# A change to a kernel

A Trainium2 kernel in Tile for eight cores. Each change is traced through the code before it is run; then its result is given, and at the end why.

## The reference

~~~python
import numpy as np
import jax
import jax.numpy as jnp
def _softmax(x, axis=-1):
    return jax.nn.softmax(x, axis=axis)
def _gelu(x):
    return jax.nn.gelu(x, approximate=True)
def _silu(x):
    return jax.nn.silu(x)
def _sigmoid(x):
    return jax.nn.sigmoid(x)
def _layernorm(x, axis=-1, eps=1e-05):
    m = jnp.mean(x, axis=axis, keepdims=True)
    v = jnp.var(x, axis=axis, keepdims=True)
    return (x - m) / jnp.sqrt(v + eps)
def _scatter_add(tgt, idx, src, axis=0):
    return tgt.at[idx].add(src)
def _segment_sum(src, seg, n):
    return jax.ops.segment_sum(src, seg, n)
kernel_name = 'mk_prb_d1_jaxref_r8_6be1d0'
def setup_float32(seed: int=0):
    np.random.seed(seed)
    _w = jnp.asarray
    def _L0_attn_setup():
        import jax, jax.numpy as jnp
        import numpy as np
        import math
        HIDDEN = 128
        HEADS = 16
        HEAD_DIM = HIDDEN // HEADS
        B, S = (2, 256)
        def _xavier(key, shape):
            fan_in, fan_out = (shape[1], shape[0])
            limit = math.sqrt(6.0 / (fan_in + fan_out))
            return jax.random.uniform(key, shape, jnp.float32, -limit, limit)
        key = jax.random.key(0)
        ks = jax.random.split(key, 5)
        x = jax.random.normal(ks[0], (B, S, HIDDEN), jnp.float32)
        Wq = _xavier(ks[1], (HIDDEN, HIDDEN))
        Wk = _xavier(ks[2], (HIDDEN, HIDDEN))
        Wv = _xavier(ks[3], (HIDDEN, HIDDEN))
        Wo = _xavier(ks[4], (HIDDEN, HIDDEN))
        bq = jnp.zeros((HIDDEN,), jnp.float32)
        bk = jnp.zeros((HIDDEN,), jnp.float32)
        bv = jnp.zeros((HIDDEN,), jnp.float32)
        bo = jnp.zeros((HIDDEN,), jnp.float32)
        return {'x': x, 'Wq': Wq, 'bq': bq, 'Wk': Wk, 'bk': bk, 'Wv': Wv, 'bv': bv, 'Wo': Wo, 'bo': bo}
    _L0_attn_in = _L0_attn_setup()
    def _L0_ffn_setup():
        import jax, jax.numpy as jnp
        import numpy as np
        key = jax.random.key(0)
        k1, k2, k3 = jax.random.split(key, 3)
        B, T, D, E = (4, 256, 128, 8)
        x = jax.random.normal(k1, (B, T, D), dtype=jnp.float32)
        gate_w = jax.random.normal(k2, (E, D), dtype=jnp.float32) * (1.0 / np.sqrt(D))
        bound = float(np.sqrt(6.0 / (D + D)))
        We = jax.random.uniform(k3, (E, D, D), dtype=jnp.float32, minval=-bound, maxval=bound)
        return {'x': x, 'gate_w': gate_w, 'We': We}
    _L0_ffn_in = _L0_ffn_setup()
    _d = {'L0_attn_x': _L0_attn_in['x'], 'L0_attn_Wq': _L0_attn_in['Wq'], 'L0_attn_bq': _L0_attn_in['bq'], 'L0_attn_Wk': _L0_attn_in['Wk'], 'L0_attn_bk': _L0_attn_in['bk'], 'L0_attn_Wv': _L0_attn_in['Wv'], 'L0_attn_bv': _L0_attn_in['bv'], 'L0_attn_Wo': _L0_attn_in['Wo'], 'L0_attn_bo': _L0_attn_in['bo'], 'L0_ffn_gate_w': _L0_ffn_in['gate_w'], 'L0_ffn_We': _L0_ffn_in['We']}
    _x0 = _d['L0_attn_x']
    _d['L0_attn_x'] = jax.random.normal(jax.random.fold_in(jax.random.key(0), 1), (32, 256, 128), dtype=_x0.dtype)
    del _x0
    return _d
def reference_float32(L0_attn_x, L0_attn_Wq, L0_attn_bq, L0_attn_Wk, L0_attn_bk, L0_attn_Wv, L0_attn_bv, L0_attn_Wo, L0_attn_bo, L0_ffn_gate_w, L0_ffn_We):
    def _L0_attn_ref(x, Wq, bq, Wk, bk, Wv, bv, Wo, bo):
        import jax, jax.numpy as jnp
        import numpy as np
        import math
        HIDDEN = 128
        HEADS = 16
        HEAD_DIM = HIDDEN // HEADS
        B, S = (2, 256)
        def _xavier(key, shape):
            fan_in, fan_out = (shape[1], shape[0])
            limit = math.sqrt(6.0 / (fan_in + fan_out))
            return jax.random.uniform(key, shape, jnp.float32, -limit, limit)
        b, s, d = x.shape
        h, hd = (HEADS, HEAD_DIM)
        q = (x @ Wq.T + bq).reshape(b, s, h, hd).transpose(0, 2, 1, 3)
        k = (x @ Wk.T + bk).reshape(b, s, h, hd).transpose(0, 2, 1, 3)
        v = (x @ Wv.T + bv).reshape(b, s, h, hd).transpose(0, 2, 1, 3)
        scores = jnp.einsum('bhqd,bhkd->bhqk', q, k) / math.sqrt(hd)
        causal = jnp.tril(jnp.ones((s, s), bool))
        scores = jnp.where(causal, scores, -jnp.inf)
        attn = jax.nn.softmax(scores, axis=-1)
        out = jnp.einsum('bhqk,bhkd->bhqd', attn, v)
        out = out.transpose(0, 2, 1, 3).reshape(b, s, d)
        return out @ Wo.T + bo
    def _L0_ffn_ref(x, gate_w, We):
        import jax, jax.numpy as jnp
        import numpy as np
        top_k = 2
        logits = jnp.einsum('btd,ed->bte', x, gate_w)
        top_val, top_idx = jax.lax.top_k(logits, top_k)
        top_w = jax.nn.softmax(top_val, axis=-1)
        y_all = jnp.einsum('btd,edm->btem', x, We)
        x_experts = jnp.take_along_axis(y_all, top_idx[..., None], axis=2)
        out = jnp.sum(x_experts * top_w[..., None], axis=2)
        return out
    x = L0_attn_x
    xn = _layernorm(x, axis=-1)
    x = x + _L0_attn_ref(xn, L0_attn_Wq, L0_attn_bq, L0_attn_Wk, L0_attn_bk, L0_attn_Wv, L0_attn_bv, L0_attn_Wo, L0_attn_bo) + _L0_ffn_ref(xn, L0_ffn_gate_w, L0_ffn_We)
    return x
_drawn_inputs = setup_float32
def setup_float32(seed=0):
    import zlib
    import numpy as np
    out = dict(_drawn_inputs(seed))
    spreads = {'L0_attn_bq': (0.0, 0.582),
     'L0_attn_bk': (0.0, 0.8),
     'L0_attn_bv': (0.0, 0.1),
     'L0_attn_bo': (0.0, 0.1)}
    factors = {}
    for name, (base, spread) in spreads.items():
        noise = np.random.default_rng([zlib.crc32(name.encode()), seed]).standard_normal(out[name].shape)
        drawn = base * np.exp(spread * noise) if base else spread * noise
        out[name] = jnp.asarray(drawn.astype(out[name].dtype))
    for name, factor in factors.items():
        out[name] = (out[name] * factor).astype(out[name].dtype)
    return out
def setup_inputs():
    return {k: jnp.asarray(v).astype(jnp.bfloat16) for k, v in setup_float32(0).items()}
def reference(**inputs):
    out = reference_float32(**{k: v.astype(jnp.float32) for k, v in inputs.items()})
    return jax.tree.map(lambda v: v.astype(jnp.bfloat16), out)
~~~

## The kernel

This version passes the check below.

~~~python
import numpy as np
import ml_dtypes
from concourse import mybir
import concourse.bass as bass
from concourse.libnrt import (
    PhysicalAddress,
    get_dma_mask_from_physical,
    logical_to_physical_core_id,
)
BF = mybir.dt.bfloat16
F32 = mybir.dt.float32
AF = mybir.ActivationFunctionType
OP = mybir.AluOpType
AX = mybir.AxisListType
NEG = -1e30
LIMIT = 80.0
def input_shard_spec():
    return {"L0_attn_x": (("core_a", "core_b", "hbm"), None, None)}
def bc(ap, axis, n):
    ap = ap.unsqueeze(axis)
    shape = list(ap.shape)
    shape[axis] = n
    return ap.to_broadcast(shape)
def constants():
    p = np.arange(128)
    ident = np.eye(128)
    r = p % 32
    col = np.arange(128)
    maskl = (r[:, None] == (col % 32)[None, :]).astype(np.float64)
    nat = 2 * (r % 16) + r // 16
    maskr = np.where(nat[:, None] > nat[None, 0:32], NEG, 0.0)
    maskp = np.zeros((128, 384))
    for c in (0, 96, 160, 192, 288, 352):
        maskp[:, c:c + 32] = maskr
    kmask = ((p[:, None] % 32) // 8 == np.arange(128)[None, :] // 32).astype(np.float64)
    vmask = (p[:, None] // 32 == np.arange(4)[None, :]).astype(np.float64)
    selbo = np.zeros((128, 128))
    selbo[8, :] = 1.0
    ones = np.ones((128, 128))
    hind = (p[:, None] // 8 == np.arange(16)[None, :]).astype(np.float64)
    parts = dict(ident=ident, maskl=maskl, maskr=maskr, maskp=maskp, kmask=kmask,
                 vmask=vmask, selbo=selbo, ones=ones, hind=hind)
    off, o = {}, 0
    for k, v in parts.items():
        off[k] = (o, o + v.shape[1])
        o += v.shape[1]
    blob = np.concatenate(list(parts.values()), axis=1).astype(ml_dtypes.bfloat16)
    c = np.arange(256)
    tok = 32 * (c // 32) + 2 * (c % 16) + (c % 32) // 16
    causal = np.where(tok[None, :] > tok[:, None], NEG, 0.0).reshape(2, 128, 256).transpose(1, 0, 2)
    return blob, off, np.ascontiguousarray(causal.reshape(128, 512)).astype(ml_dtypes.bfloat16)
PARTS = [
    [(0, 0, 0, 256), (256, 1, 128, 128)],
    [(0, 2, 128, 128), (128, 3, 128, 128), (256, 4, 128, 128)],
    [(0, 1, 32, 96), (96, 2, 64, 64), (160, 3, 96, 32), (192, 5, 160, 96), (288, 6, 192, 64), (352, 7, 224, 32)],
]
USES = [[(0, 0), (0, 1), (1, 1)], [(2, 1), (3, 1), (4, 1)], [(1, 0), (2, 0), (3, 0), (5, 1), (6, 1), (7, 1)]]
def kernel(tc, ins, outs):
    nc = tc.nc
    x = ins["L0_attn_x"]
    out = outs[0]
    blob, off, causal = constants()
    blob_d = nc.inline_tensor(blob.view(np.uint8), name="cblob").bitcast(BF)
    causal_d = nc.inline_tensor(causal.view(np.uint8), name="ccausal").bitcast(BF)
    NB = blob.shape[1]
    scale = float(1.0 / np.sqrt(8.0))
    nc.scalar.preload_act_table_set("natural_log_exp_and_others")
    wscr = nc.dram_tensor("wscr", [64, 128], BF)
    with tc.sbuf_pool(name="sb", bufs=1) as sb, tc.sbuf_pool(name="eb", bufs=6) as eb, \
            tc.psum_pool(name="ps", bufs=1) as ps:
        def T(shape, dt, name):
            return sb.tile(shape, dt, name=name)
        xt = T([128, 4, 2, 128], BF, "xt")
        cb = T([128, NB], BF, "cb")
        rows = T([9, 128], BF, "rows")
        w4 = T([128, 4, 128], BF, "w4")
        we = T([128, 8, 128], BF, "we")
        C = {k: cb[:, a:b] for k, (a, b) in off.items()}
        bcol = T([128, 4], BF, "bcol")
        def xload(b0, b1):
            nc.sync.dma_start(out=xt[:, b0:b1].rearrange("p b t d -> p b (t d)"),
                              in_=x[b0:b1].rearrange("b (p t) d -> p b (t d)", t=2))
        def wload(i, n):
            nc.sync.dma_start(out=w4[:, i], in_=ins["L0_attn_" + n][:, :])
        def loads():
            for i, n in enumerate(["bq", "bk"]):
                nc.gpsimd.dma_start(out=bcol[:, i:i + 1], in_=ins["L0_attn_" + n][:].unsqueeze(1))
            xload(0, 1)
            nc.sync.dma_start(out=cb[:], in_=blob_d[:, :])
            wload(1, "Wk")
            wload(0, "Wq")
            xload(1, 4)
            wload(2, "Wv")
            nc.sync.dma_start(out=rows[0:8, :], in_=ins["L0_ffn_gate_w"][:, :])
            wload(3, "Wo")
            nc.sync.dma_start(out=we[:], in_=ins["L0_ffn_We"][:, :, :].rearrange("e d m -> d e m"))
            nc.sync.dma_start(out=causal_s[:].rearrange("p a b -> p (a b)"), in_=causal_d[:, :])
            nc.gpsimd.dma_start(out=bcol[:, 2:3], in_=ins["L0_attn_bv"][:].unsqueeze(1))
            nc.gpsimd.dma_start(out=rows[8:9, :], in_=ins["L0_attn_bo"][:].unsqueeze(0))
        SA = ps.tile([128, 3, 512], F32, name="SA")
        SB = ps.tile([128, 2, 512], F32, name="SB")
        AVt = ps.tile([128, 512], F32, name="AV")
        AV = AVt[:, 0:288].rearrange("p (t s j e) -> p t s j e", t=2, s=4, j=4)
        MI = ps.tile([128, 512], F32, name="MI")
        FV = ps.tile([128, 512], F32, name="FV")
        MIb = MI[:].bitcast(BF).rearrange("p (a b) -> p a b", b=128)
        FVb = FV[:].bitcast(BF).rearrange("p (a b) -> p a b", b=128)
        SBb = SB[:].rearrange("p a b -> p (a b)").bitcast(BF).rearrange("p (a b) -> p a b", b=128)
        stats = T([128, 8, 6], F32, "stats")
        mv = T([128, 8, 2], F32, "mv")
        lnv = T([128, 8], F32, "lnv")
        rstd = T([128, 8], F32, "rstd")
        nm = T([128, 8], F32, "nm")
        epsc = T([128, 1], F32, "epsc")
        xn = T([128, 8, 128], BF, "xn")
        xT = T([128, 8, 128], BF, "xT")
        xnT = T([128, 4, 8, 2, 16], BF, "xnT")
        wT = T([128, 4, 128], BF, "wT")
        gT = T([128, 8], BF, "gT")
        gc = T([128, 8], F32, "gc")
        ghl = T([128, 16], BF, "ghl")
        bT = T([128, 4], F32, "bT")
        bqs = T([128, 1], F32, "bqs")
        bvb = T([128, 128], BF, "bvb")
        QT = T([128, 4, 256], BF, "QT")
        KT = T([128, 4, 8, 32], BF, "KT")
        Kz = T([128, 4, 8, 128], BF, "Kz")
        Vc = T([128, 4, 32, 9], BF, "Vc")
        Vx = T([128, 4, 32, 4, 9], BF, "Vx")
        vm = T([128, 4], F32, "vm")
        at = T([128, 4, 2, 128], BF, "at")
        attnT = T([128, 4, 256], BF, "attnT")
        rec = T([128, 4, 2, 16], F32, "rec")
        xc = T([128, 4, 256], F32, "xc")
        cbc = T([128, 128], F32, "cbc")
        wbt = T([128, 8, 8, 128], BF, "wbt")
        xs = T([128, 8, 8, 128], BF, "xs")
        yo = T([128, 4, 256], BF, "yo")
        recv = T([128, 8, 4, 256], BF, "recv")
        causal_s = T([128, 2, 256], BF, "causal_s")
        mq = T([128, 2], F32, "mq")
        mk = T([128, 2], F32, "mk")
        pm = T([128, 2], BF, "pm")
        tot = T([128, 2, 2, 16], F32, "tot")
        ts = T([128, 1], F32, "ts")
        hsel = T([128, 16], F32, "hsel")
        hb = T([1, 17], F32, "hb")
        okf = T([1, 1], mybir.dt.int32, "okf")
        mm = nc.tensor.matmul
        def bound_k(b):
            nc.vector.tensor_reduce(mk[:, b - 2:b - 1], KT[:, b].rearrange("d k p -> d (k p)"), AX.X, OP.max,
                                    apply_absolute_value=True)
        def bound_q(b):
            nc.vector.tensor_reduce(mq[:, b - 2:b - 1], QT[:, b], AX.X, OP.max, apply_absolute_value=True)
        def bound_sum():
            nc.vector.tensor_reduce(ts[:], tot[:].rearrange("p b t h -> p (b t h)"), AX.X, OP.add)
            nc.vector.tensor_tensor(mq[:], mq[:], mk[:], OP.mult)
            nc.vector.tensor_scalar(pm[:, 1:2], ts[:], LIMIT * 1e-30, None, OP.mult)
            nc.vector.tensor_reduce(pm[:, 0:1], mq[:], AX.X, OP.max)
        def bound_mm():
            mm(spare(14)[0:1, 0:16], lhsT=pm[:, 0:1], rhs=C["hind"], start=True, stop=False, skip_group_check=True)
            mm(spare(14)[0:1, 16:17], lhsT=pm[:, 1:2], rhs=C["ones"][:, 0:1], start=False, stop=True,
               skip_group_check=True)
        def bound_ok():
            nc.vector.tensor_scalar(hb[:], spare(14)[0:1, 0:17], LIMIT, None, OP.is_le)
            nc.vector.tensor_reduce(okf[:], hb[:], AX.X, OP.min)
        ok = []
        def bound_load():
            ok.append(nc.values_load(okf[0:1, 0:1], min_val=0, max_val=1))
        vn = T([128, 4, 2, 128], BF, "vn")
        Kh = T([128, 256], BF, "Kh")
        sS = T([128, 2, 256], F32, "sS")
        eS = T([128, 2, 256], BF, "eS")
        eT = T([128, 4, 128], BF, "eT")
        mx = T([128, 2], F32, "mx")
        dS = T([128, 2], F32, "dS")
        rS = T([128, 2], F32, "rS")
        def safe(late):
            Qf = QT[:].rearrange("d b q -> d (b q)")
            Kf = KT[:].rearrange("d b k p -> d (b k p)")
            Xf = xnT[:].rearrange("d b k t p -> d (b k t p)")
            Vf = vn[:].rearrange("p b h d -> p (b h d)")
            Af = at[:].rearrange("p b t d -> p (b t d)")
            hind = off["hind"][0]
            with tc.For_i(0, 4, 1) as b:
                for h in range(2):
                    mm(MI[:, 128 * h:128 * h + 128], lhsT=Xf[:, bass.ds(b * 256 + 128 * h, 128)],
                       rhs=wT[:, 2], start=(h == 0), stop=(h == 1), skip_group_check=True)
                nc.vector.tensor_copy(Vf[:, bass.ds(b * 256, 256)], MI[:, 0:256])
                with tc.For_i(0, 16, 1) as hd:
                    nc.vector.tensor_scalar(Kh[:], Kf[:, bass.ds(b * 256, 256)], hsel[:, bass.ds(hd, 1)], None, OP.mult)
                    for t in range(2):
                        mm(SA[:, 0, 256 * t:256 * t + 256], lhsT=Qf[:, bass.ds(b * 256 + 128 * t, 128)], rhs=Kh[:],
                           start=(t == 0), stop=(t == 1), skip_group_check=True)
                    nc.vector.tensor_tensor(sS[:], SA[:, 0].rearrange("p (t k) -> p t k", t=2), causal_s[:], OP.add)
                    nc.vector.tensor_reduce(mx[:], sS[:], AX.X, OP.max, negate=True)
                    for t in range(2):
                        nc.scalar.activation(eS[:, t], sS[:, t], AF.Exp, bias=mx[:, t:t + 1],
                                             accum_out=dS[:, t:t + 1])
                    for i in range(4):
                        nc.tensor.transpose(SBb[:, i], eS[:, i // 2, 128 * (i % 2):128 * (i % 2) + 128], C["ident"])
                    nc.vector.tensor_copy(eT[:], SBb[:, 0:4])
                    for i in range(4):
                        t, h = i // 2, i % 2
                        mm(MI[:, 8 * t:8 * t + 8], lhsT=eT[:, i], rhs=Vf[:, bass.ds(b * 256 + hd * 8 + 128 * h, 8)],
                           start=(i == 0), stop=(i == 3), skip_group_check=True)
                    nc.vector.reciprocal(rS[:], dS[:])
                    for t in range(2):
                        nc.vector.tensor_scalar(Af[:, bass.ds(b * 256 + hd * 8 + 128 * t, 8)], MI[:, 8 * t:8 * t + 8],
                                                rS[:, t:t + 1], None, OP.mult)
            for b in range(4):
                attnt(b)
                attn_ev(b)
                for t in range(2):
                    mm(MI[:, 256 + 128 * t:384 + 128 * t], lhsT=attnT[:, b, 128 * t:128 * t + 128], rhs=wT[:, 3],
                       start=(t == 0), stop=(t == 1), skip_group_check=True)
                nc.vector.tensor_tensor(xc[:, b], xc[:, b], MI[:, 256:512], OP.add)
            nc.vector.memset(attnT[:, 0:2], 0.0)
            nc.vector.memset(QT[:, 2:4], 0.0)
            nc.vector.memset(Vx[:, 2:4, :, :, 0:8].rearrange("p b a j e -> p (b a j) e"), 0.0)
            nc.vector.memset(SA[:], 0.0)
            nc.vector.memset(SB[:], 0.0)
            nc.vector.memset(AVt[:, 0:288], 1.0)
            for e in late:
                nc.vector.memset(e, 1.0)
        def ln_bn(*bs):
            for b in bs:
                for t in range(2):
                    nc.vector.bn_stats(stats[:, 2 * b + t], xt[:, b, t])
        def ln_aggr(*bs):
            for b in bs:
                for t in range(2):
                    nc.vector.bn_aggr(mv[:, 2 * b + t], stats[:, 2 * b + t])
        def ln_rstd(b0, b1):
            s = slice(2 * b0, 2 * b1)
            nc.scalar.activation(lnv[:, s], mv[:, s, 1], AF.Ln, bias=epsc[:], scale=1.0)
            nc.scalar.activation(rstd[:, s], lnv[:, s], AF.Exp, scale=-0.5)
        def ln_xn(b):
            for i in (2 * b, 2 * b + 1):
                nc.vector.tensor_scalar(xn[:, i], xt[:, b, i % 2], mv[:, i, 0:1], rstd[:, i:i + 1],
                                        OP.subtract, OP.mult)
        def ln_xn_pool(b0, b1):
            sl = slice(2 * b0, 2 * b1)
            nc.gpsimd.tensor_scalar(nm[:, sl], mv[:, sl, 0], -1.0, 0.0, OP.mult, OP.add)
            for i in range(2 * b0, 2 * b1):
                nc.gpsimd.tensor_scalar(xn[:, i], xt[:, i // 2, i % 2], nm[:, i:i + 1], rstd[:, i:i + 1],
                                        OP.add, OP.mult)
        def x_t(b0, b1):
            for i in range(2 * (b1 - b0)):
                nc.tensor.transpose(FVb[:, i], xt[:, b0 + i // 2, i % 2], C["ident"])
        def x_ev(b0, b1):
            nc.scalar.activation(xT[:, 2 * b0:2 * b1], FVb[:, 0:2 * (b1 - b0)], AF.Copy)
        def xn_t(b):
            for t in range(2):
                nc.tensor.transpose(MIb[:, t], xn[:, 2 * b + t], C["ident"])
        def xn_ev(b):
            nc.vector.tensor_copy(xnT[:, b].rearrange("d k t p -> d t k p"),
                                  MIb[:, 0:2].rearrange("d t (k p) -> d t k p", p=16))
        def wtr(i, j):
            for k in range(i, j):
                nc.tensor.transpose(SBb[:, k], w4[:, k], C["ident"])
        def wev(i, j, eng=None):
            if eng is None:
                nc.scalar.activation(wT[:, i:j], SBb[:, i:j], AF.Copy)
            else:
                eng.tensor_copy(wT[:, i:j], SBb[:, i:j])
        def wo_t():
            nc.tensor.transpose(FVb[:, 0], w4[:, 3], C["ident"])
        def wo_ev():
            nc.vector.tensor_copy(wT[:, 3], FVb[:, 0])
        def bias():
            nc.vector.tensor_copy(bT[:, 0:2], bcol[:, 0:2])
            nc.vector.tensor_scalar(bqs[:], bT[:, 0:1], scale, None, OP.mult)
        def wgate_t():
            nc.tensor.transpose(FVb[:, 7, 0:8], rows[0:8, :], C["ident"][0:8, 0:8])
        def wgate_c():
            nc.vector.tensor_copy(gT[:], FVb[:, 7, 0:8])
        def wgate_m():
            mm(FV[:, 472:480], lhsT=C["ones"], rhs=gT[:], start=True, stop=True, skip_group_check=True)
        GD = [
            lambda: nc.vector.scalar_tensor_tensor(gc[:], FV[:, 472:480], -1.0 / 128.0, gT[:], OP.mult, OP.add),
            lambda: nc.vector.tensor_copy(ghl[:, 0:8], gc[:]),
            lambda: nc.vector.tensor_tensor(ghl[:, 8:16], gc[:], ghl[:, 0:8], OP.subtract),
        ]
        def qk_mm(b):
            r = xnT[:, b].rearrange("d k t p -> d (k t p)")
            mm(MI[:, 256:512], lhsT=wT[:, 1], rhs=r, start=True, stop=True)
            mm(MI[:, 0:256], lhsT=wT[:, 0], rhs=r, start=True, stop=True)
        def k_ev(b):
            nc.vector.tensor_scalar(KT[:, b].rearrange("d k p -> d (k p)"), MI[:, 256:512],
                                    bT[:, 1:2], None, OP.add)
        def q_ev(b):
            nc.scalar.activation(QT[:, b], MI[:, 0:256], AF.Identity, bias=bqs[:], scale=scale)
        def kz(b, ks, eng=None):
            o = Kz[:, b].rearrange("p k (j c) -> p k j c", j=4)
            km = C["kmask"].rearrange("p (j c) -> p j c", j=4)
            n = len(range(8)[ks])
            (eng or nc.vector).tensor_tensor(o[:, ks], bc(KT[:, b, ks], 2, 4), bc(km, 1, n), OP.mult)
        def v_ps(b):
            return AVt if b == 0 else MI
        def v_mm(b):
            P = v_ps(b)
            wv = wT[:, 2].rearrange("d (s j e) -> d j s e", s=4, j=4)
            for kb in range(8):
                l = xnT[:, b, kb].rearrange("d t p -> d (t p)")
                for j in range(4):
                    mm(P[32 * j:32 * j + 32, 32 * kb:32 * kb + 32], lhsT=l, rhs=wv[:, j],
                       start=(kb == 0), stop=(kb == 7), skip_group_check=True)
        def v_ev(b):
            nc.vector.tensor_copy(Vc[:, b, :, 0:8], v_ps(b)[:, 0:256].rearrange("p (a e) -> p a e", e=8))
        def v_x(b, nd):
            for j in range(4):
                eng = nc.vector if j < nd else nc.gpsimd
                eng.tensor_scalar(Vx[:, b, :, j], Vc[:, b], vm[:, j:j + 1], 1.0, OP.mult, OP.mult)
        def gates_mm():
            for i in range(8):
                for h in range(2):
                    mm(FV[:, 384 + 8 * i:392 + 8 * i], lhsT=xT[:, i], rhs=ghl[:, 8 * h:8 * h + 8],
                       start=(i == 0 and h == 0), stop=(h == 1), skip_group_check=True)
        z = FV[:, 384:448].rearrange("p (a e) -> p a e", e=8)
        top = T([128, 8, 8], F32, "top")
        dz = T([128, 8, 8], F32, "dz")
        sel = T([128, 8, 8], F32, "sel")
        ez = T([128, 8, 8], F32, "ez")
        sm = T([128, 8], F32, "sm")
        rs = T([128, 8], F32, "rs")
        wb = T([128, 8, 8], BF, "wb")
        wts = T([64, 128], BF, "wts")
        V = nc.vector
        def g_max():
            for i in range(8):
                V.max(top[:, i], z[:, i])
        G1 = [
            lambda: V.tensor_tensor(dz[:], z, bc(top[:, :, 0], 2, 8), OP.subtract),
            lambda: V.tensor_tensor(sel[:], z, bc(top[:, :, 1], 2, 8), OP.is_ge),
            lambda: V.tensor_tensor(dz[:], dz[:], bc(rstd[:], 2, 8), OP.mult),
        ]
        def g_exp():
            nc.scalar.activation(ez[:], dz[:], AF.Exp)
        G2 = [
            lambda: V.tensor_tensor(ez[:], ez[:], sel[:], OP.mult),
            lambda: V.tensor_reduce(sm[:], ez[:], AX.X, OP.add),
            lambda: V.reciprocal(rs[:], sm[:]),
            lambda: V.tensor_tensor(wb[:], ez[:], bc(rs[:], 2, 8), OP.mult),
        ]
        def wtrans():
            nc.tensor.transpose(FVb[0:64, 6], wb[:].rearrange("p a e -> p (a e)"), C["ident"])
        def wtrans_ev():
            V.tensor_copy(wts[:], FVb[0:64, 6])
            nc.sync.dma_start(out=wscr[:, :], in_=wts[:])
            for h in range(4):
                nc.sync.dma_start(
                    out=wbt[:, 2 * h:2 * h + 2].rearrange("p a e q -> p (a e q)"),
                    in_=wscr[16 * h:16 * h + 16, :].rearrange("a q -> (a q)").partition_broadcast(128))
        def xscale(i, eng=None):
            (eng or nc.vector).tensor_tensor(xs[:, i].rearrange("d e (k p) -> d e k p", p=16),
                                             bc(xnT[:, i // 2, :, i % 2], 1, 8),
                                             wbt[:, i].rearrange("d e (k p) -> d e k p", p=16), OP.mult)
        def resid():
            mm(FV[:, 256:384], lhsT=bvb[:], rhs=wT[:, 3], start=True, stop=False)
            mm(FV[:, 256:384], lhsT=C["selbo"][0:9, :], rhs=rows[:], start=False, stop=True)
        def bvb_():
            nc.vector.tensor_copy(bvb[:], bcol[:, 2:3].to_broadcast([128, 128]))
        def cbc_ev():
            nc.vector.tensor_copy(cbc[:], FV[:, 256:384])
        def resid_x(b):
            nc.gpsimd.tensor_tensor(xc[:, b].rearrange("p (t d) -> p t d", t=2), xt[:, b],
                                    bc(cbc[:], 1, 2), OP.add)
        ep = [sb.tile([128, 3, 2, 3, 128], BF, name=f"ep{i}") for i in range(3)]
        def fill_mm(g, chunks):
            st = (SA, SB)[g % 2]
            depth = max(len(PARTS[c]) for (_, c, _) in chunks)
            for n in range(depth):
                for i, (b, c, s) in enumerate(chunks):
                    if n >= len(PARTS[c]):
                        continue
                    o, kb, q, W = PARTS[c][n]
                    R = slice(32 * s, 32 * s + 32)
                    mm(st[:, i, o:o + W], lhsT=Kz[R, b, kb], rhs=QT[R, b, q:q + W],
                       start=(n == 0), stop=False, skip_group_check=True)
            for i, (b, c, s) in enumerate(chunks):
                R = slice(32 * s, 32 * s + 32)
                o, src = ((0, "maskr"), (256, "maskr"), (0, "maskp"))[c]
                w = C[src].shape[1]
                mm(st[:, i, o:o + w], lhsT=C["maskl"][R, :], rhs=C[src][R, :],
                   start=False, stop=True, skip_group_check=True)
        SAFE_AT = 14
        def safe_if():
            with tc.If(ok[0] == 0):
                safe(late)
        pcount = [0]
        late = []
        def fill_exp(g, chunks, es):
            st = (SA, SB)[g % 2]
            es[g] = []
            nf = sum(1 for ch in chunks if ch[1] < 2)
            i0 = 0
            runs = []
            for i, ch in enumerate(chunks):
                kind = ch[1] == 2
                if runs and runs[-1][0] == kind:
                    runs[-1][2] = i + 1
                else:
                    runs.append([kind, i, i + 1])
            for kind, a, z in runs:
                if not kind:
                    e = eb.tile([128, 3, 384], BF, name="e")
                    nc.scalar.activation(e[:, 0:z - a], st[:, a:z, 0:384], AF.Exp)
                    if g == SAFE_AT:
                        late.append(e[:, 0:z - a])
                    for i in range(a, z):
                        es[g].append((chunks[i], [e[:, i - a, 128 * k:128 * k + 128] for k in range(3)]))
                else:
                    e = ep[pcount[0] % 3]
                    pcount[0] += 1
                    v = st[:, a:z, 0:384].rearrange("p c (t w) -> p c t w", t=2)
                    o = 0
                    if g == SAFE_AT:
                        late.append(e[:, 0:z - a])
                    for k in range(3):
                        W = 96 - 32 * k
                        nc.scalar.activation(e[:, 0:z - a, :, k, 128 - W:128], v[:, :, :, o:o + W], AF.Exp)
                        o += W
                    for i in range(a, z):
                        es[g].append((chunks[i], [e[:, i - a, k // 3, k % 3] for k in range(6)]))
        def av(chunk, ls):
            b, c, s = chunk
            for (kb, t), l in zip(USES[c], ls):
                mm(AV[:, t, s], lhsT=l, rhs=Vx[:, b, 4 * kb + s].rearrange("p j e -> p (j e)"),
                   start=(s == 0 and kb == 0 and t == 0), stop=False, skip_group_check=True)
        def norm(b):
            a = AVt[:, 0:288].rearrange("p (t h e) -> p t h e", t=2, e=9)
            nc.vector.reciprocal(rec[:, b], a[:, :, :, 8])
            for t in range(2):
                nc.vector.tensor_tensor(at[:, b, t].rearrange("p (h e) -> p h e", e=8), a[:, t, :, 0:8],
                                        bc(rec[:, b, t], 2, 8), OP.mult)
            if b < 2:
                nc.vector.tensor_tensor(tot[:, b], a[:, :, :, 8], rec[:, b], OP.add)
        def spare(g):
            return SA[:, 2, 384:512] if g % 2 == 0 else SB[:, 1, 384:512]
        def attnt(b, g=None):
            o = MIb[:, 0:2] if g is None else spare(g).bitcast(BF).rearrange("p (a b) -> p a b", b=128)
            for t in range(2):
                nc.tensor.transpose(o[:, t], at[:, b, t], C["ident"])
        def attn_ev(b, g=None):
            o = MIb[:, 0:2] if g is None else spare(g).bitcast(BF).rearrange("p (a b) -> p a b", b=128)
            nc.vector.tensor_copy(attnT[:, b].rearrange("d (t k p) -> d k t p", t=2, p=16),
                                  o.rearrange("d a (k t p) -> d (a k) t p", t=2, p=16))
        def acc(b):
            return FV[:, 256:512] if b % 2 == 0 else MI[:, 0:256]
        def ffn(b, ts=(0, 1)):
            for t in ts:
                i = 2 * b + t
                o = acc(b)[:, 128 * t:128 + 128 * t]
                for e in range(8):
                    mm(o, lhsT=xs[:, i, e], rhs=we[:, e], start=(t == 0 and e == 0), stop=False,
                       skip_group_check=True)
        def wo(b):
            for t in range(2):
                o = acc(b)[:, 128 * t:128 + 128 * t]
                mm(o, lhsT=attnT[:, b, 128 * t:128 * t + 128], rhs=wT[:, 3],
                   start=False, stop=True, skip_group_check=True)
        def yo_ev(b):
            nc.vector.tensor_tensor(yo[:, b], acc(b), xc[:, b], OP.add)
        stream = [(b, c, s) for b in range(4) for c in range(3) for s in range(4)]
        fills, i = [], 0
        while i < 48:
            m = 3 if len(fills) % 2 == 0 else 2
            fills.append(stream[i:i + m])
            i += m
        es = {}
        hold = []
        left = [12] * 4
        def both(*fns):
            return list(fns)
        L = lambda f, *a: (lambda: f(*a))
        A8 = slice(0, 8)
        dm = T([128, 512], BF, "dm")
        def warm(n, fv=0):
            o = FV[:, 0:224] if fv else AVt[:, 288:512]
            for _ in range(n):
                mm(o, lhsT=dm[:, 0:128], rhs=dm[:, 0:224], start=False, stop=True, skip_group_check=True)
        WARM = 6
        WS = [3, 3, 4, 4, 4, 0, 2, 3, 3, 3, 4, 3]
        BG = {
            0: [L(v_mm, 0), L(xn_t, 1), L(wgate_m), L(ln_bn, 3), L(xn_ev, 1), L(v_ev, 0), GD[0], L(ln_aggr, 2, 3), GD[1],
                L(v_x, 0, 2), GD[2]],
            1: [L(qk_mm, 1), L(k_ev, 1), L(kz, 1, slice(5, 8), nc.gpsimd), L(kz, 1, slice(0, 5))],
            2: [L(q_ev, 1), L(ln_rstd, 2, 4), L(gates_mm), L(g_max), L(ln_xn_pool, 2, 4)],
            3: [L(v_mm, 1), L(v_ev, 1), L(v_x, 1, 0)] + G1 + [L(bvb_)],
            4: [L(g_exp), L(xn_t, 2), L(wo_t), L(xn_ev, 2), G2[0], L(wo_ev), G2[1]],
            5: [L(qk_mm, 2), G2[2], G2[3], L(norm, 0), L(warm, 3, 1)],
            6: [L(k_ev, 2), L(q_ev, 2), L(resid), L(kz, 2, A8), L(cbc_ev), L(resid_x, 0)],
            7: [L(v_mm, 2), L(v_ev, 2), L(v_x, 2, 0), L(resid_x, 1), L(bound_k, 2)],
            8: [L(attnt, 0), L(attn_ev, 0), L(bound_q, 2)],
            9: [L(xn_t, 3), L(xn_ev, 3), L(resid_x, 2)],
            10: [L(qk_mm, 3), L(norm, 1), L(k_ev, 3), L(kz, 3, A8), L(xscale, 0), L(resid_x, 3)],
            11: [L(q_ev, 3), L(attnt, 1, 12), L(bound_k, 3), L(bound_q, 3), L(attn_ev, 1, 12), L(xscale, 1), L(xscale, 3, nc.gpsimd)],
            12: [L(v_mm, 3), L(ffn, 0, (0,)), L(bound_sum), L(v_ev, 3), L(xscale, 2)],
            13: [L(bound_mm), L(bound_ok), L(ffn, 0, (1,)), L(v_x, 3, 2), L(xscale, 4)],
            14: [L(bound_load), L(safe_if), L(wo, 0), L(ffn, 1, (0, 1)), L(yo_ev, 0), L(xscale, 5), L(xscale, 7, nc.gpsimd)],
            15: [L(wo, 1), L(norm, 2), L(yo_ev, 1), L(ffn, 2, (0,)), L(xscale, 6)],
            16: [L(ffn, 2, (1,)), L(attnt, 2, 17), L(attn_ev, 2, 17), L(ffn, 3, (0,))],
            17: [L(wo, 2), L(yo_ev, 2), L(ffn, 3, (1,))],
        }
        norm_at = {5: 0, 10: 1, 15: 2}
        PRE = {6: 4, 11: 3, 16: 2}
        def flush(normed):
            while hold:
                ch, ei = hold[0]
                if ch[0] > 0 and left[ch[0] - 1] == 0 and (ch[0] - 1) not in normed:
                    return
                hold.pop(0)
                av(ch, ei)
                left[ch[0]] -= 1
        with tc.manual_schedule():
            loads()
            nc.gpsimd.memset(epsc[:], 1e-5)
            nc.gpsimd.memset(Vc[:, :, :, 8:9], 1.0)
            nc.gpsimd.tensor_copy(vm[:], C["vmask"])
            nc.gpsimd.tensor_copy(hsel[:], C["hind"])
            nc.vector.memset(dm[:].bitcast(F32), 0.5)
            for i, t_ in enumerate(ep):
                for k in range(3):
                    v = t_[:, :, :, k, 0:32 + 32 * k].bitcast(F32)
                    (nc.gpsimd if i == 2 else nc.vector).memset(v, 0.0)
            outer = tc.collective(replica_groups=[list(range(8))], shared_outs=[recv[:]], sems=4)
            cc = outer.__enter__()
            for i in range(WARM):
                mm(AVt[:], lhsT=dm[:, 0:128], rhs=dm[:], start=True, stop=True)
            ln_bn(0)
            ln_aggr(0)
            ln_rstd(0, 1)
            bias()
            x_t(0, 1)
            x_ev(0, 1)
            wtr(0, 2)
            wev(0, 2)
            ln_xn(0)
            xn_t(0)
            xn_ev(0)
            x_t(1, 4)
            x_ev(1, 4)
            qk_mm(0)
            warm(6)
            wgate_t()
            ln_bn(1)
            k_ev(0)
            q_ev(0)
            ln_aggr(1)
            kz(0, slice(0, 2))
            ln_rstd(1, 2)
            wtr(2, 3)
            warm(3)
            fill_mm(0, fills[0])
            kz(0, slice(2, 5))
            wgate_c()
            kz(0, slice(5, 8), nc.gpsimd)
            wev(2, 3, nc.vector)
            ln_bn(2)
            ln_xn(1)
            for g, ch in enumerate(fills):
                fill_exp(g, ch, es)
                if g + 1 < len(fills):
                    fill_mm(g + 1, fills[g + 1])
                if g > 0:
                    hold.extend(es[g - 1])
                if g == 6:
                    wtrans()
                    wtrans_ev()
                warm(PRE.get(g, 0), 1)
                if g >= 3:
                    flush([b for gg, b in norm_at.items() if gg < g])
                for fn in BG.get(g, []):
                    fn()
                if True:
                    warm(WS[g] if g < len(WS) else 0, g >= 10)
            hold.extend(es[len(fills) - 1])
            flush([0, 1, 2])
            norm(3)
            attnt(3, 17)
            attn_ev(3, 17)
            wo(3)
            yo_ev(3)
        if True:
            ov = out[:, :, :].rearrange("(r b) (p t) d -> p r b (t d)", b=4, t=2)
            for arm in tc.SwitchCoreId([mybir.EngineType.Pool, mybir.EngineType.SP], n=256):
                rank = arm.logical % 8
                me = logical_to_physical_core_id(arm.logical, arm.node_id_4)
                base = arm.logical - rank
                root = logical_to_physical_core_id(base, arm.node_id_4)
                pa = PhysicalAddress.from_phys(root, node_id=arm.node_id_4)
                if rank == 0:
                    masks = [get_dma_mask_from_physical(
                        logical_to_physical_core_id(base + r, arm.node_id_4), root) for r in range(1, 8)]
                    total = sum(bin(m).count("1") for m in masks)
                    cc.wait_entry_barrier(synchronizes=[recv[:]])
                    for b in range(4):
                        nc.sync.dma_start(out=ov[:, 0, b], in_=yo[:, b])
                        cc.wait_inc(cc.sems[b], total, acquire=[recv[:, 1:8, b]])
                        nc.sync.dma_start(out=ov[:, 1:8, b], in_=recv[:, 1:8, b])
                else:
                    mask = get_dma_mask_from_physical(me, root)
                    for b in range(4):
                        cc.remote_dma(recv[:, rank, b], yo[:, b], remote_sem=cc.sems[b], pid=pa.pnc,
                                      routing_id=pa.rid, dma_engine_mask=mask)
        outer.__exit__(None, None, None)
~~~

## The check

Each version is built for the chip and then run in the instruction-level simulator with its race detector on. The run must end, and the outputs must be finite and agree with the reference within bounds. A version can fail by a data race, a semaphore race, a deadlock, NaN or inf, wrong values, a read of memory that it has not written, or a refusal by the build. The simulator fills memory that was never written with NaN and refuses most reads of bytes that still belong to an earlier tile. Tile gives a tile its slot at its first write; tiles of one tag take their slots in the order in which the code first writes them, while other ready work may be reordered; a deadlock over slots is found when the kernel is built. The race detector takes semaphore waits and drains, with what follows from them, as order. Queue order serves between TensorE's matmuls and transposes, except in the row-tile case below; on another engine it does not order a compute instruction's write after an earlier compute instruction's read, whatever the distance. It also counts as data races, when nothing orders them, two engines on one PSUM bank and 32-partition quadrant, reads included; two matmuls from different row tiles of one tiling mode into one bank and quadrant; and two Pool instructions in which different Q7 cores both read or both write the same 16 partitions, the cores being counted from each operand's start partition. A wait on an engine's compute instruction covers its earlier compute instructions. Most reads of SBUF or PSUM bytes last written under another tensor's name are refused, padding included.

## Change 1, to the kernel above

~~~diff
--- before.py
+++ after.py
@@ -13,7 +13,7 @@
 OP = mybir.AluOpType
 AX = mybir.AxisListType
 NEG = -1e30
-LIMIT = 80.0
+LIMIT = 1.0
 def input_shard_spec():
     return {"L0_attn_x": (("core_a", "core_b", "hbm"), None, None)}
 def bc(ap, axis, n):
~~~

### Trace

1. The diff has one hunk: `LIMIT = 80.0` becomes `LIMIT = 1.0`. The name is used in `bound_sum` (`LIMIT * 1e-30`, into `pm[:, 1:2]`) and in `bound_ok` (`is_le` on `spare(14)[0:1, 0:17]`). No shape, tag, bank, index or semaphore changes.

2. First use: does the new factor alter the sanity term? `pm[:, 1:2]` holds ts·LIMIT·1e-30, and its sum over partitions is compared with LIMIT, so the test is still sum(ts) <= 1e30. bf16 holds 1e-30 times ordinary sums. This use is neutral.

3. Second use: does the head bound exceed 1? Wq entries have variance (6/256)/3 = 0.0078, and `xn` has unit variance, so q has a standard deviation near 1 before its bias. The maximum over 256 columns is about 3, or 1.1 after 1/sqrt(8). K reaches about 3. The product is about 3 per partition, and `hind` adds 8 partitions: roughly 25 to 30 per head. Every such value is above 1 (and below 80), so `hb` holds zeros, `okf` is 0, and `with tc.If(ok[0] == 0)` is taken.

4. So `safe(late)` now runs. Are its inputs written? `xnT` is complete at g=9, `QT`/`KT` at g=11, `causal_s` and `hsel` before the loop, and `xc[:, 3]` at g=10. `ok[0]` comes from `bound_load`, which precedes `safe_if` in `BG[14]`. All are written.

5. Is its arithmetic right? For b=0, `MI` columns 0:128 start the bank and 128:256 find clear bits and overwrite, as the Trainium skill's PSUM page states. For hd=0, a middle 7 and the last 15, `Af` offset b·256+8·hd+128·t and `Vf` offset b·256+8·hd+128·h stay in range (3·256+120+128+8 = 1024). In the four value matmuls, i=0 starts, i=1 adds, i=2 overwrites clear columns 8:16, i=3 adds. Each `xc[:, b]` receives a correct attention term.

6. What does it clobber? `SA[:, 0]` was already read by `fill_exp(14)`. `SBb` overwrites fill 15, and SB is then zeroed, so `fill_exp(15)` gives exp(0)=1. `MI` is free: `ffn(1)` comes after the branch. FV, holding `ffn(0)`, is untouched.

7. Does the remaining fast path then add zero? Batches 0 and 1: `attnT[:, 0:2]` is zeroed before `wo(0)` and `wo(1)`. These close.

8. Batch 2: where does AV stand? Fills alternate 3 and 2 chunks, so fill 14 starts at chunk 7·5 = 35. Chunks 24 to 35 are b=2; 35 is (2, 2, 3), and 36 and 37 are b=3. At g=14 `flush` consumes es[13], chunks 33 and 34. Thus AV holds a partial sum for batch 2, with chunk 35 outstanding.

9. The branch then executes `nc.vector.memset(AVt[:, 0:288], 1.0)`, filling all nine e columns, numerators 0:8 included. At g=15 `flush` issues `av` for chunk 35, without start. Its columns' bits are already set and a VectorE write does not change them, so it adds: numerators gain e·0 (`Vx[:, 2:4, ..., 0:8]` is zero), denominators gain a positive count. Chunk 36 is held because 2 is not in normed.

10. Then `norm(2)` in `BG[15]` computes numerator times reciprocal. For s=0, 1, 2 (12 heads, 96 channels) that is 1·1/1 = 1; for s=3 it is 1/(1+count). So `at[:, 2]` is not zero.

11. Does a later line cancel it? `attnt(2, 17)` and `attn_ev(2, 17)` copy it into `attnT[:, 2]`, outside the zeroed 0:2. `wo(2)` adds it times `wT[:, 3]` to `acc(2)`, and `yo_ev(2)` adds `xc[:, 2]`, which already holds the true attention. Nothing subtracts the extra. It is a sum of 96 Wo entries of deviation 0.088, about 0.87 per output element, in one batch of four on each core.

12. Batch 3: chunk 36 is (3, 0, 0), whose first matmul has start=True and clears AV's bits; numerators are zero, `late` gives ones, denominators are positive. It adds zero. Ones left in an `ep` tile's padding affect only denominators. No NaN arises.

13. Races inside the branch: the accesses are tile accesses, whose dependencies Tile tracks, and the branch is one scheduling unit. No unordered pair shows in the printed lines.

14. Weighing: the fallback is certain to run on these inputs, and its AV fill of 1.0 leaves batch 2 with spurious unit attention. The forecast is a finished run with finite outputs and batch 2 off by nearly one unit; a race inside the never-before-run branch is the lesser possibility.

Verdict before the run: it gives wrong values (chance of passing: 9 in 100).

### Result

The version gave wrong values.

~~~text
AssertionError: relative error 2.945025e-01 > 2e-2
assert 0.2945024825540502 < 0.02
~~~

## Trying a fix

Steps 9 to 11 found it: the 0.2945 is the root-mean-square size of step 11's 0.87 in one batch of four, about 0.43, over an output near 1.5. The repair must zero AV's numerators while keeping its denominators 1, in the branch, so the fast path is untouched.

~~~diff
--- before.py
+++ after.py
@@ -222,4 +222,5 @@
             nc.vector.memset(SB[:], 0.0)
             nc.vector.memset(AVt[:, 0:288], 1.0)
+            nc.vector.memset(AVt[:, 0:288].rearrange("p (a e) -> p a e", e=9)[:, :, 0:8], 0.0)
             for e in late:
                 nc.vector.memset(e, 1.0)
~~~

With numerators 0 and denominators at least 1, `norm(2)` gives zeros: chunk 35 adds `e` times the zeroed `Vx` columns. `wo(2)` then adds nothing to `acc(2)`, and `xc[:, 2]` alone carries the attention. The second memset follows the first on VectorE over the same tile, so Tile orders them. No space or semaphore count changes. The remaining risk is a smaller error of the fallback itself, hidden under 0.2945. Chance of passing: 91 in 100.

The patched version passed the check.

The pass, still with `LIMIT = 1.0`, confirms that the numerator fill was the fault and that no second fault above the bounds lay behind it. The patched version was not run on a chip. The patch cures: it changes the values the later path reads, gives up nothing of the change, and adds one VectorE write inside the branch. Filling `AVt[:, 0:288]` with 0.0 and then only column 8 of each head with 1.0 would serve as well.

## Why change 1 failed

The rule is the code's own arithmetic: between the fill of `AVt` and `norm(2)` no matmul touches 12 of the 16 heads, so what the fill wrote is what gets divided. The Trainium skill's PSUM page, on VectorE writes leaving `has_written` unchanged, matters only for the four heads of s=3. Before the change the branch was not taken: the unchanged kernel passes, and the branch's fill would have left its batch 2 just as wrong. A chip would give the same wrong batch 2 (not run).

The trace in hindsight. The forecast was right. Steps 8 to 11 decided it, and they hold. Recounted: fill 14 starts at chunk 35; `flush` at g=14 ends at chunk 34; 12 heads times 8 give 96 channels; 3·256+120+128+8 = 1024. The denominator count left open in step 9 is 96 per t: three matmuls, each with 32 unmasked rows of ones.

The head bound of step 3 is an estimate; the result is consistent with the branch running, and so is the pass after a patch that acts only inside it. Step 13's open doubt about a race is settled for the simulator only: the patched version, still at 1.0, passed with the race detector on.

To carry over. When a changed threshold makes a dormant fallback run, follow every buffer it fills into the later unconditional code, and check that a value fit for a denominator was not also written to the numerators beside it.
